# A change to a kernel

A Trainium2 kernel in raw Bass. Each change is traced through the code before it is run; then its result is given, and at the end why.

## The inputs

From the reference program:

~~~python
kernel_name = 'mk_cond_seq_d1_seqx_r2_a3c5b6'
~~~

The reference program's inputs, by name, type and shape:

~~~text
x: float32 [2, 2048, 576]
cond_1152: float32 [2, 576]
L0_cond_w_mod: float32 [576, 3456]
L0_cond_b_mod: float32 [3456]
L0_cond_w_qkv: float32 [576, 1728]
L0_cond_b_qkv: float32 [1728]
L0_cond_g_q: float32 [36]
L0_cond_g_k: float32 [36]
L0_cond_w_proj: float32 [576, 576]
L0_cond_b_proj: float32 [576]
L0_cond_w1: float32 [576, 2304]
L0_cond_b1: float32 [2304]
L0_cond_w2: float32 [2304, 576]
L0_cond_b2: float32 [576]
~~~

## The kernel

This version passes the check below. Parts that the changes do not touch are left out, as marked.

~~~python
import concourse.bass as bass
import numpy as np
from concourse import mybir
from collections import namedtuple
from contextlib import ExitStack
F32 = mybir.dt.float32
F32R = mybir.dt.float32r
F16 = mybir.dt.float16
BF16 = mybir.dt.bfloat16
I32 = mybir.dt.int32
ALU = mybir.AluOpType
ACT = mybir.ActivationFunctionType
# ... lines 13 to 15 left out
HD = H // NH
MLP = 4 * H
EPS = 1e-6
# ... lines 19 to 21 left out
KC = KF + 1
CH = 512
TPC = CH // P
NCH = N // CH
NT = N // P
GH = 4
NG = NH // GH
GW = GH * HD
QK = 2 * GH
# ... lines 31 to 38 left out
WS = 64.0
# ... lines 40 to 51 left out
class Start:
# ... lines 53 to 55 left out
    def __init__(self, nc, ctx, keep, place, ps, wq, xhi, x, c, w_mod, b_mod, w_qkv, b_qkv, g_q, g_k, b2, gates_dram):
        sb = lambda n, s, d, at: place("st_" + n, s, d, at)
        sem = lambda n: ctx.enter_context(nc.semaphore("st_" + n))
        self.nc, self.keep, self.ps, self.wq = nc, keep, ps, wq
# ... lines 60 to 75 left out
        later = self.later = [sb(f"later{g}", [P, QK, N // 2], F32, at) for g, at in ((2, 126720), (3, 75520))]
        self.word = [[t[:, i, N // 4:N // 4 + self.COLS] for i in range(self.SLICED)] for t in later]
        self.word_hi = [t[:, QK - 1, N // 4:N // 4 + self.COLS // 2].bitcast(F16) for t in later]
        self.lone = sb("lone", [P, 8], F32, 211040)
        self.lone_mean = sb("lone_mean", [P, 8], F32, 211072)
        self.c_loaded, self.small_loaded, self.b2_loaded = sem("c_loaded"), sem("small_loaded"), sem("b2_loaded")
        self.zeroed, self.exp_ready, self.silu_step, self.silu_ready = sem("zeroed"), sem("silu_exp"), sem("silu_step"), sem("silu_ready")
        self.gain_step, self.ident_zero, self.ident_done = sem("gain_step"), sem("ident_zero"), sem("ident_done")
        self.wm_loaded = [[sem(f"wm{s}_loaded{n}") for n in range(2)] for s in range(2)]
        self.rows_ready, self.rows_taken, self.turned, self.cols_ready = sem("rows_ready"), sem("rows_taken"), sem("turned"), sem("cols_ready")
        self.gates_ready, self.gates_stored = sem("gates_ready"), sem("gates_stored")
        self.mods_stored = sem("mods_stored")
        self.landed = [sem(f"landed{g}") for g in range(self.AHEAD)]
        self.blank, self.mean_ready, self.centred, self.high, self.low = sem("blank"), sem("mean"), sem("centred"), sem("high"), sem("low")
        self.ones_ready, self.stk_ready = sem("ones"), sem("stk_ready")
        self.w_loaded, self.w_sum, self.w_mean, self.w_centred, self.w_high, self.w_low = (
            sem("w_" + n) for n in ("loaded", "sum", "mean", "centred", "high", "low"))
# ... lines 93 to 159 left out
        nc, keep, gain2, bound = self.nc, self.keep, self.gain2, self.bound
# ... lines 161 to 170 left out
    def rows_of(self, pe, s):
        nc, vecs = self.nc, (2, 4)[s]
        tiles = ([self.wm_first[:, k, :] for k in range(KC)],
                 [self.wm_low[:, k, :] for k in range(3)] + [self.wm_mid[:, :], self.wm_tail[:, :]])[s]
        for k in range(KC):
# ... lines 176 to 180 left out
            for bank, c0, c1 in ((6, 0, 512), (7, 512, H)):
                for q in range(vecs):
                    last = nc.tensor.matmul(self.ps[32 * q:32 * q + 32, bank, 0:c1 - c0], self.sT[0:rows, k, :],
                                            tiles[k][0:rows, q * H + c0:q * H + c1], start=(k == 0), stop=(k == KC - 1))
# ... lines 185 to 197 left out
    def take_cols(self, act, s):
        act.wait_ge(self.turned, s + 1)
        vecs, cols = (2, 4)[s], self.keep.cols
        many = lambda ap, ks: ap.rearrange("p (k q b r) -> p q b k r", k=ks, q=vecs, b=B)[:, :, :, :, 0]
        parts = (((self.ps[:, 6, 0:64 * KC], 0, KC),), ((self.ps[:, 6, :], 0, KF), (self.ps[:, 7, 0:P], KF, KC)))[s]
        for v, add in ((0, 0.0), (1, 1.0)):
            for src, k0, k1 in parts:
                last = act.activation(cols[:, :, 2 * s + v, k0:k1], many(src, k1 - k0)[:, s + v, :, :], ACT.Copy, bias=add)
        last.then_inc(self.cols_ready, 1)
    def scale_gates(self, act, free):
        act.wait_ge(free, 3)
        act.wait_ge(self.rows_taken, 2)
        act.activation(self.gate_rows[:, 0, :], self.rows[1][:, 0:H], ACT.Copy, scale=1.0 / WS).then_inc(self.gates_ready, 1)
# ... lines 211 to 214 left out
    def centre(self, dve, g):
# ... lines 216 to 218 left out
        nc.vector.tensor_reduce(mean.rearrange("p (k e) -> p k e", e=8), whole, AX.X, ALU.add).then_inc(self.mean_ready, 1)
        dve.wait_ge(self.mean_ready, g + 1)
        nc.vector.scalar_tensor_tensor(out=whole, in0=bcast(mean.rearrange("p (k e) -> p k e", e=8), 3, HD), scalar=-1.0 / HD, in1=whole,
                                       op0=ALU.mult, op1=ALU.add).then_inc(self.centred, 1)
    def cut_high(self, act, g):
        st, cols = self.stage[g], self.group_cols(g)
        act.wait_ge(self.centred, g + 1)
        act.activation(self.wq[:, 0:KF, cols], st[:, 0:KF, :], ACT.Copy, scale=WS).then_inc(self.high, 1)
    def cut_high_tail(self, act, g):
        st, cols = self.stage[g], self.group_cols(g)
        if g:
            act.wait_ge(self.low, g)
        act.activation(self.wq[0:KT, 8, cols], st[0:KT, KF, :], ACT.Copy, scale=WS)
        act.activation(self.tails[KT:P], st[KT:P, KF, :], ACT.Copy, scale=WS)
        act.wait_ge(self.blank, 1)
        act.activation(self.wq[0:KT + 1, 9, cols], st[0:KT + 1, KC, :], ACT.Copy, scale=WS)
        act.activation(self.bias_hi[96:97], st[96:97, KC, :], ACT.Copy, scale=WS).then_inc(self.high, 1)
    def lower(self, out, src, hi):
        return self.nc.vector.scalar_tensor_tensor(out=out, in0=src, scalar=WS, in1=hi, op0=ALU.mult, op1=ALU.subtract)
    def cut_low(self, dve, g):
        st, cols, wq = self.stage[g], self.group_cols(g), self.wq
# ... lines 240 to 242 left out
        st, cols, wq = self.stage[g], self.group_cols(g), self.wq
        dve.wait_ge(self.high, 2 * g + 2)
        self.lower(wq[KT:P, 8, cols], st[KT:P, KF, :], self.tails[KT:P])
        self.lower(wq[96:97, 9, cols], st[96:97, KC, :], self.bias_hi[96:97]).then_inc(self.low, 1)
    def slice_at(self, G, u, late=0):
        return (G, u - 1 - late) if G in (0, 1) and isinstance(u, int) and 1 <= u - late <= self.SLICED else None
    def sum_word(self, dve, n, i):
        if n or i:
            dve.wait_ge(self.w_mean, n * self.SLICED + i)
        dve.wait_ge(self.w_loaded, 16 * 8 * (n + 1))
        self.nc.vector.tensor_reduce(self.lone[:, :], self.word[n][i][:, 0:2 * GW].rearrange("p (e d) -> p e d", d=HD), AX.X, ALU.add).then_inc(self.w_sum, 1)
    def centre_word(self, pool, n, i):
        m, heads = n * self.SLICED + i, self.word[n][i][:, 0:2 * GW].rearrange("p (e d) -> p e d", d=HD)
        pool.wait_ge(self.w_sum, m + 1)
        if m:
            pool.wait_ge(self.w_centred, m)
        pool.tensor_scalar(self.lone_mean[:, :], self.lone[:, :], 1.0 / HD, None, ALU.mult).then_inc(self.w_mean, 1)
        pool.wait_ge(self.w_mean, m + 1)
        pool.tensor_tensor(heads, heads, bcast(self.lone_mean[:, :], 2, HD), ALU.subtract).then_inc(self.w_centred, 1)
    def high_word(self, act, n, i):
        cols, word, wq = self.group_cols(self.AHEAD + n), self.word[n][i], self.wq
        act.wait_ge(self.w_centred, n * self.SLICED + i + 1)
        if i < KF:
            last = act.activation(wq[:, i, cols], word, ACT.Copy, scale=WS)
        elif i == KF:
            act.activation(wq[0:KT, 8, cols], word[0:KT], ACT.Copy, scale=WS)
            last = act.activation(self.word_hi[n][KT:P], word[KT:P], ACT.Copy, scale=WS)
        else:
            act.wait_ge(self.w_low, n * self.SLICED + i)
            act.activation(wq[0:KT + 1, 9, cols], word[0:KT + 1], ACT.Copy, scale=WS)
            last = act.activation(self.word_hi[n][96:97], word[96:97], ACT.Copy, scale=WS)
        last.then_inc(self.w_high, 1)
    def low_word(self, dve, n, i):
        cols, word, wq = self.group_cols(self.AHEAD + n), self.word[n][i], self.wq
        dve.wait_ge(self.w_high, n * self.SLICED + i + 1)
        if i < KF:
            last = self.lower(wq[:, KF + i, cols], word, wq[:, i, cols])
        elif i == KF:
            last = self.lower(wq[KT:P, 8, cols], word[KT:P], self.word_hi[n][KT:P])
        else:
            last = self.lower(wq[96:97, 9, cols], word[96:97], self.word_hi[n][96:97])
        last.then_inc(self.w_low, 1)
def split_products(xhi, xlo, w, tokens, cols, bias=True):
    for k in range(KF):
        yield xhi[:, k, tokens], w[:, k, cols]
        yield xhi[:, k, tokens], w[:, KF + k, cols]
        yield xlo[:, k, tokens], w[:, k, cols]
    yield xhi[:, KF, tokens], w[:, 8, cols]
    if bias:
        yield xlo[0:97, KF, tokens], w[0:97, 9, cols]
    else:
        yield xlo[:, KF, tokens], w[:, 8, cols]
def attention_mlp(nc, keep, place, x, c, w_mod, b_mod, w_qkv, b_qkv, g_q, g_k, b2, sums_dram, den_dram, rden_dram, mods_dram, out, halves,
                  w_proj, b_proj, w1, b1, w2, gates_dram):
    with ExitStack() as ctx:
        sem = lambda n: ctx.enter_context(nc.semaphore("at_" + n))
        xf = x.rearrange("b n h -> (b n) h")
        GROUPS = B * NG
        TILES = (GROUPS - 1) * NT
# ... lines 302 to 307 stand in the diff
        RAWS, STORED = 10, (4, 4, 2, 2, 2, 2)
        sb = lambda n, s, d, at: place("at_" + n, s, d, at)
        wq = sb("wq", [P, 10, 3 * H], F16, 0)
        xhi = sb("xhi", [P, KC, N], F16, 34560)
        xlo = sb("xlo", [P, KC, N], F16, 55040)
        qk_even = sb("qk_even", [P, QK, N], F16, 75520)
        v32 = sb("v32", [P, 2 * NT, GH, HD], F32, 108288)
        qk_odd = sb("qk_odd", [P, QK, N], F16, 126720)
        stk = sb("stk", [P, 2, TPC, QK, P], F16, 126720)
        sq = sb("sq", [P, TPC, 2 * GW], F32, 143104)
        xc = sb("xc", [P, 2, TPC, QK, HD], F32, 147712)
        p = sb("p", [P, NP, 2 * CH], F32, 159488)
        plo = sb("plo", [P, NP, 2 * CH], F32R, 175872)
        xin = sb("xin", [P, 2 * TPC, H], F32, 159488)
        y = sb("y", [P, TPC, KC * P], F32, 177920)
        aff = sb("aff", [P, 2, CH], F32, 188160)
        v16 = sb("v16", [P, 2, NT, VP], F16, 192256)
        vr = sb("vr", [P, 2, NT, RP], F32R, 196992)
        oT = sb("oT", [VW, CH], F32, 201856)
        tstk = sb("tstk", [P, QK, P], F16, 203904)
        txc = sb("txc", [P, QK, HD], F32, 205952)
        xy = sb("xy", [P, KC * P], F32, 207104)
        nmv = sb("nmv", [P, NT, 2], F32, 209664)
        nrstd = sb("nrstd", [P, 2, NT], F32, 209792)
        tssq = sb("tssq", [P, 2, QK], F32, 209920)
        diag = sb("diag", [P, P], F16, 209984)
        nmax = sb("nmax", [P, 1], F32, 210240)
        mv = sb("mv", [P, TPC, 2], F32, 210272)
        rstd = sb("rstd", [P, 2, TPC], F32, 210304)
        ssq = sb("ssq", [P, 2, 2, TPC * QK], F32, 210336)
        stats = sb("stats", [P, TPC, 2, 6], F32, 210848)
        nstats = stats[:, 0, :, :]
        pgate = keep.gate[:, 16:20]
        qkT = (qk_even, qk_odd)
        ps = ctx.enter_context(nc.psum_tensor("at_ps", [P, 8, 512], F32))
        mm_bank = lambda i: ps[:, i, :]
        acc = ps[:, 4:6, :].rearrange("p a n -> p (a n)")
        row_bank = lambda G: ps[:, 7 if G else 5, :]
        tile_pair = ps[:, 6:8, :].rearrange("p a n -> p (a n)")
        def tile_bank(X, c0, c1):
            return tile_pair[:, bass.ds((X % 2) * CH + c0, c1 - c0)]
        x_loaded = [sem("x_loaded0"), sem("x_loaded1")]
        stats_ready, mv_ready, var_ready, rstd_ready, y_ready = sem("stats"), sem("mv"), sem("var"), sem("rstd"), sem("y")
        xt_ready, aff_ready, xhi_ready, xlo_ready = sem("xt"), sem("aff"), sem("xhi"), sem("xlo")
        qkv_ready, raw_ready = sem("qkv"), sem("raw")
        sq_ready, ssq_ready, msq_ready, hrstd_ready = sem("sq"), sem("ssq"), sem("msq"), sem("hrstd")
        yn_ready, yg_ready, high_ready, low_ready = sem("yn"), sem("yg"), sem("high"), sem("low")
        tq_stored = [sem(f"tq_stored{n}") for n in range(len(STORED))]
        scores_ready, exp_done, plo_ready, pv_done = sem("scores"), sem("exp"), sem("plo"), sem("pv")
        oT_ready, oT_stored = sem("oT"), sem("oT_stored")
        t_mm, t_sq, t_ssq, t_msq, t_rstd, t_yn, t_yg, t_high, t_low, t_stored = (
            sem("t_" + n) for n in ("mm", "sq", "ssq", "msq", "rstd", "yn", "yg", "high", "low", "stored"))
        n_loaded, n_stats, n_mv, n_var, n_rstd = (sem("n_" + n) for n in ("loaded", "stats", "mv", "var", "rstd"))
        n_rows, n_hole, n_scaled, n_hat, n_hi, n_lo, n_turned = (
            sem("n_" + n) for n in ("rows", "hole", "scaled", "hat", "hi", "lo", "turned"))
        w_loaded, w_high, w_low, w_stored = sem("w_loaded"), sem("w_high"), sem("w_low"), sem("w_stored")
        SLICED = NG
        SLICES = Mlp.SLICES
# ... lines 366 to 370 left out
        vh_ready, head_ready, first_head = sem("vh"), sem("head"), sem("first_head")
        g_scores, g_max, g_diag, g_row, g_done = sem("g_scores"), sem("g_max"), sem("g_diag"), sem("g_row"), sem("g_done")
# ... lines 373 to 391 left out
        def _(sp):
            def load_x(t):
                if t >= 2:
                    sp.wait_ge(y_ready, t - 1)
                sp.dma_start(xin[:, (t % 2) * TPC:(t % 2 + 1) * TPC, :],
                             xf[t * CH:(t + 1) * CH, :].rearrange("(i p) n -> p i n", p=P)).then_inc(x_loaded[t % 2], 16)
            def turn_heads(m):
                t, i0, i1, _, n = PARTS[m]
                sp.wait_ge(low_ready, m + 1)
                sp.wait_ge(high_ready, 2 * m + 2)
                for i in range(i0, i1):
# ... lines 403 to 415 left out
            start.load_b2(sp, y_ready)
# ... lines 417 to 424 left out
            for stored, tiles in zip(tq_stored, STORED):
                sp.wait_ge(stored, 16 * tiles)
# ... lines 427 to 481 left out
                if 0 <= i < SLICES:
                    src, half, r0, cols = slices[i]
                    n = src.shape[0]
                    sp.wait_ge(w_low, i + 1)
                    for h, part in enumerate((word_hi, word_lo)):
                        sp.dma_start(half[h, r0:r0 + n, cols].rearrange("p (a n) -> p a n", a=2), part[0:n]).then_inc(w_stored, 16)
                if G == GROUPS - 2 and u == rest.DEN_IN:
                    rest.load_den(sp, 0)
                if G == GROUPS - 2 and u == UNITS - 1:
                    rest.store_rden(sp, 0)
                if G == GROUPS - 1:
                    if u == 0:
                        sp.wait_ge(w_stored, 32 * SLICES + 32)
                    rest.sync_early(sp, u)
                if r is not None:
                    sp.wait_ge(n_lo, r + 2)
                    if r + 1 not in (HAT_FIRST[2], NT):
                        load_hat(r + 1)
                    for part, whole in ((hat_hi, xhi), (hat_lo, xlo)):
                        sp.dma_start_transpose(whole[:, :, r * P:(r + 1) * P], part[hat_in(G, u)[2]]).then_inc(n_turned, 16)
            for G in range(GROUPS):
                for u in range(UNITS):
                    unit(G, u)
            store_sums(GROUPS - 1, UNITS - 1)
            sp.wait_ge(oT_stored, OS * (GROUPS * UNITS + OT))
            rest.sync(sp)
        @block.gpsimd
        def _(pool):
            gate = lambda n: pool.tensor_tensor(pgate[:, n:n + 1], keep.eps[:, 0:1], keep.eps[:, 0:1], ALU.add)
            def head(Hh):
                part, h = (Hh // GH) % 2, Hh % GH
                v = v32[:, part * NT:(part + 1) * NT, h, :]
                pool.wait_ge(pv_done, max(Hh - 1, 0) * NCH * STEPS + 1)
                gate(0)
                pool.tensor_copy(vr[:, Hh % 2, :, 0:HD], v)
                pool.tensor_copy(v16[:, Hh % 2, :, 0:HD], v).then_inc(vh_ready, 1)
                pool.wait_ge(vh_ready, Hh)
                gate(1)
                pool.tensor_tensor(v16[:, Hh % 2, :, RW:VW], v, v16[:, Hh % 2, :, 0:HD], ALU.subtract).then_inc(head_ready, 1)
            def head_of(n, t0, t1):
                v, tiles = v32[:, t0:t1, 0, :], slice(t0, t1)
                pool.wait_ge(raw_ready, RAWS if t1 == NT else 2 * t1 // TPC)
                gate(2)
                pool.tensor_copy(vr[:, 0, tiles, 0:HD], v)
                pool.tensor_copy(v16[:, 0, tiles, 0:HD], v).then_inc(first_head, 1)
                pool.wait_ge(first_head, 2 * n + 1)
                gate(1)
                pool.tensor_tensor(v16[:, 0, tiles, RW:VW], v, v16[:, 0, tiles, 0:HD], ALU.subtract).then_inc(first_head, 1)
            def tile_power(X):
                if X in EPS_BY_POOL:
                    pool.wait_ge(t_ssq, X + 1)
                    pool.tensor_tensor(tssq[:, 1, :], tssq[:, 0, :], keep.head_eps[:, 0:QK], ALU.add).then_inc(t_msq, 1)
                pool.wait_ge(t_msq, X + 1)
                pool.tensor_tensor(tssq[:, 1, :], tssq[:, 1, :], keep.power[:, 0:QK], ALU.pow).then_inc(t_rstd, 1)
            def rstd_of(t):
                pool.wait_ge(mv_ready, t + 1)
                pool.tensor_tensor(rstd[:, 0, :], mv[:, :, 1], keep.eps[:, 0:TPC], ALU.add).then_inc(var_ready, 1)
                pool.wait_ge(var_ready, t + 1)
                pool.tensor_tensor(rstd[:, 1, :], rstd[:, 0, :], keep.power[:, 0:TPC], ALU.pow).then_inc(rstd_ready, 1)
# ... lines 541 to 549 stand in the diff
            pool.memset(keep.power[:, :], -0.5)
            pool.memset(keep.eps[:, :], EPS)
            pool.memset(keep.head_eps[:, :], HD * EPS * WS * WS)
            pool.memset(keep.ones16[:, :], 1.0).then_inc(start.ident_zero, 1)
            pool.wait_ge(start.ident_zero, 3)
            for m in (keep.ident, keep.ident16):
                last = pool.affine_select(out=m[:, :], in_=m[:, :], compare_op=ALU.not_equal, fill=1.0,
                                          base=0, pattern=[[-1, P]], channel_multiplier=1)
            last.then_inc(start.ident_done, 1)
            rstd_of(0)
# ... lines 560 to 566 stand in the diff
            pool.memset(v16[:, :, :, HD:HD + 1], 1.0)
            pool.memset(vr[:, :, :, HD:HD + 1].bitcast(F32), 1.0).then_inc(start.ones_ready, 1)
            rstd_of(3)
            pool.wait_ge(start.rows_ready, 2)
            for a in range(2):
                pool.memset(stk[:, a, :, 0:GH, 0:1], 0.0)
                pool.memset(stk[:, a, :, GH:QK, 0:1], 1.0)
                pool.memset(stk[:, a, :, :, SW:P], 0.0).then_inc(start.stk_ready, 1)
            power(1)
            head_of(0, 0, NT // 2)
            for m in range(2, len(PARTS)):
                power(m)
            tile_power(0)
            head_of(1, NT // 2, NT)
            for U in range(GROUPS * UNITS):
                G, u = U // UNITS, U % UNITS
                if U == RSTD_IN * UNITS:
                    pool.wait_ge(n_mv, NT + 1)
                    pool.tensor_tensor(nrstd[:, 0, :], nmv[:, :, 1], keep.eps[:, 0:1].broadcast_to([P, NT]), ALU.add).then_inc(n_var, 1)
                    pool.wait_ge(n_var, 1)
                    pool.tensor_tensor(nrstd[:, 1, :], nrstd[:, 0, :], keep.power[:, 0:NT], ALU.pow).then_inc(n_rstd, 1)
                if (G in HAT_GROUPS and u == 0) or (G == HATS_IN and u == LATE_FROM):
                    n = 2 if G > HATS_IN else int(u == LATE_FROM)
                    pool.wait_ge(n_rows, 16 * (1, 3, 4)[n])
                    if n < 2:
                        pool.memset(hat_lo[n][:, H:KC * P], 1.0)
                    pool.tensor_scalar(scale_row[n], scale_row[n], 1.0, None, ALU.add).then_inc(n_hole, 1)
                if U + 1 < TILES:
                    tile_power(U + 1)
                if start.slice_at(G, u):
                    start.centre_word(pool, *start.slice_at(G, u))
                if G == GROUPS - 1:
                    rest.gpsimd_early(pool, u)
                if u % NCH == 2 and U // NCH + 1 < B * NH:
                    head(U // NCH + 1)
            rest.gpsimd(pool)
        @block.scalar
        def _(act):
            def tile_high(X):
                act.wait_ge(t_yg, X + 1)
                act.wait_ge(t_stored, 16 * X + 16)
                act.copy(tstk[:, :, 1:1 + HD], txc[:, :, :]).then_inc(t_high, 1)
            def tile_high_again():
                act.copy(tstk[:, 0:GH, 1 + 2 * HD:SW], txc[:, 0:GH, :])
                act.copy(tstk[:, GH:QK, 1 + HD:1 + 2 * HD], txc[:, GH:QK, :]).then_inc(t_high, 1)
            def tile_v(X, row):
                act.wait_ge(t_mm, X + 1)
                act.activation(v32[:, bass.ds(row, 1), :, :].rearrange("p a h d -> p (a h d)"), tile_bank(X, 2 * GW, 3 * GW),
                               ACT.Copy, scale=1.0 / WS)
            def tile_square(X):
                act.wait_ge(t_low, X + 1)
                act.wait_ge(t_high, 2 * X + 1)
                act.activation(txc[:, :, :].rearrange("p e d -> p (e d)"), tile_bank(X, 0, 2 * GW), ACT.Square).then_inc(t_sq, 1)
            def keep_oT(U):
                act.wait_ge(pv_done, U * STEPS + 1)
                act.wait_ge(oT_stored, (U + 1) * OS)
                act.copy(oT[:, :], acc[0:VW, bass.ds(((U + 1) % 2) * CH, CH)]).then_inc(oT_ready, 1)
            def hat_high(n, r):
# ... lines 625 to 628 left out
            def word_high(i):
                act.wait_ge(w_loaded, 16 * i + 16)
                act.wait_ge(w_stored, 32 * i + 32)
                act.activation(word_hi, word, ACT.Copy, scale=WS).then_inc(w_high, 1)
            def unit(G, u, sliced=False):
# ... lines 634 to 636 left out
                X = U + 1
# ... lines 638 to 682 left out
            def raw(n):
                t, i0, i1 = (n // 2, 2 * (n % 2), 2 * (n % 2) + 2) if n < RAWS - TPC else (NCH - 1, n - RAWS + TPC, n - RAWS + TPC + 1)
                act.wait_ge(qkv_ready, n + 1)
                if t >= 2 and i0 == 0:
                    act.wait_ge(low_ready, t - 1)
                    act.wait_ge(high_ready, 2 * t - 2)
                act.copy(xc[:, t % 2, i0:i1, :, :].rearrange("p i e d -> p i (e d)"), ps[:, i0:i1, 0:2 * GW])
                act.activation(v32[:, t * TPC + i0:t * TPC + i1, :, :].rearrange("p i h d -> p i (h d)"),
                               ps[:, i0:i1, 2 * GW:3 * GW], ACT.Copy, scale=1.0 / WS).then_inc(raw_ready, 1)
            def square(m):
                t, i0, i1, raws, _ = PARTS[m]
                act.wait_ge(raw_ready, raws)
                if m:
                    act.wait_ge(ssq_ready, m)
                act.activation(sq[:, i0:i1, :], xc[:, t % 2, i0:i1, :, :].rearrange("p i e d -> p i (e d)"), ACT.Square).then_inc(sq_ready, 1)
            def high(m):
                t, i0, i1 = PARTS[m][0:3]
# ... lines 700 to 704 left out
                part, heads = stk[:, t % 2, i0:i1, :, :], xc[:, t % 2, i0:i1, :, :]
                act.copy(part[:, :, :, 1:1 + HD], heads).then_inc(high_ready, 1)
                act.copy(part[:, :, 0:GH, 1 + 2 * HD:SW], heads[:, :, 0:GH, :])
                act.copy(part[:, :, GH:QK, 1 + HD:1 + 2 * HD], heads[:, :, GH:QK, :]).then_inc(high_ready, 1)
# ... lines 709 to 738 left out
            start.scale_gates(act, y_ready)
# ... lines 740 to 794 left out
        def _(dve):
            def tile_sum(X):
                dve.wait_ge(t_sq, X + 1)
                nc.vector.tensor_reduce(tssq[:, 0, :], txc[:, :, :], AX.X, ALU.add).then_inc(t_ssq, 1)
                if isinstance(X, int) and X in EPS_BY_POOL:
                    return
                dve.wait_ge(t_ssq, X + 1)
                nc.vector.tensor_scalar_add(tssq[:, 1, :], tssq[:, 0, :], HD * EPS * WS * WS).then_inc(t_msq, 1)
            def tile_normal(X):
                dve.wait_ge(t_rstd, X + 1)
                nc.vector.scalar_tensor_tensor(out=txc[:, :, :], in0=tile_bank(X, 0, 2 * GW).rearrange("p (e d) -> p e d", e=QK), scalar=HD ** 0.5,
# ... lines 806 to 813 left out
            def word_lower(i):
                dve.wait_ge(w_high, i + 1)
                nc.vector.scalar_tensor_tensor(out=word_lo, in0=word, scalar=WS, in1=word_hi, op0=ALU.mult, op1=ALU.subtract).then_inc(w_low, 1)
# ... lines 817 to 830 left out
            def hat_shifted(n, r):
                dve.wait_ge(n_scaled, r + 1)
                nc.vector.scalar_tensor_tensor(out=halved(xy[:, 0:H]), in0=halved(xy[:, 0:H]), scalar=nrstd[:, 1, r:r + 1], in1=shift_row[n],
                                               op0=ALU.mult, op1=ALU.add).then_inc(n_hat, 1)
# ... lines 835 to 837 left out
            def unit(G, u, sliced=False):
# ... lines 839 to 841 left out
                X = U + 1
                tail, fresh = G < GROUPS - 1, G < GROUPS - 2 or (G == GROUPS - 2 and not at_end)
                for s in range(STEPS):
# ... lines 845 to 852 left out
                    if s == 4 and start.slice_at(G, u):
                        start.sum_word(dve, *start.slice_at(G, u))
                    if s == 5 and start.slice_at(G, u, 1):
                        start.low_word(dve, *start.slice_at(G, u, 1))
                    if fresh and s == 4:
                        tile_sum(X)
                    r = stats_row(G, u, s)
                    if r is not None and s % 4 == 0:
                        dve.wait_ge(n_loaded, 16 * r + 16)
                        for h in range(2):
                            last = nc.vector.bn_stats(nstats[:, h, :], xy[:, h * HALF:(h + 1) * HALF])
                        last.then_inc(n_stats, 1)
                    if r is not None and s % 4 == 1:
                        dve.wait_ge(n_stats, r + 1)
                        nc.vector.bn_aggr(nmv[:, r, :], nstats.rearrange("p a b -> p (a b)")).then_inc(n_mv, 1)
                    if hat_in(G, u):
                        phase, r, area = hat_in(G, u)
                        if phase == 0 and s == 1:
                            hat_scaled(area, r)
                        if phase == 0 and s == 3:
                            hat_shifted(area, r)
                        if phase == 1 and s == 1:
                            hat_lower(area, r)
                        if phase == 1 and s == 6:
                            hat_scaled(area, r + 1)
                        if phase == 2 and s == 1:
                            hat_shifted(area, r + 1)
                        if phase == 2 and s == 5:
                            hat_lower(area, r + 1)
                    if sliced and s == 5:
                        word_lower(U - SLICED * UNITS)
                    if G == GROUPS - 2 and isinstance(u, int) and u == rest.INVERT_IN and s == 5:
                        rest.invert_den(dve, 0)
                    if G == GROUPS - 1:
                        rest.vector_early(dve, u, s)
            nc.vector.memset(start.cT[KT:P, KF, :], 0.0).then_inc(start.zeroed, 1)
            nc.vector.memset(wq[KT:P, 9, :], 0.0).then_inc(start.blank, 1)
            nc.vector.memset(xlo[KT:P, KF, :], 1.0)
            nc.vector.memset(tstk[:, 0:GH, 0:1], 0.0)
            nc.vector.memset(tstk[:, GH:QK, 0:1], 1.0)
            nc.vector.memset(tstk[:, :, SW:P], 0.0)
            for n, (s_, credit) in enumerate(((exp_done, 2), (pv_done, 1), (oT_ready, OT), (oT_stored, OS * OT), (g_max, 1),
                                               (t_stored, 16), (t_high, 1), (t_yn, 1), (t_low, 1), (n_mv, 1), (n_lo, 1), (n_turned, 32))):
                nc.vector.memset(keep.gate[:, n:n + 1], 0.0).then_inc(s_, credit)
            nc.vector.memset(keep.gate[:, 22:23], 0.0).then_inc(w_stored, 32)
            rest.credits()
            def stats_of(t):
                dve.wait_ge(x_loaded[t % 2], 16 * (t // 2 + 1))
                if t:
                    dve.wait_ge(mv_ready, t)
                    dve.wait_ge(y_ready, t)
                nc.vector.memset(keep.gate[:, 23:24], 0.0)
                for i in range(TPC):
                    for h in range(2):
                        last = nc.vector.bn_stats(stats[:, i, h, :], xin[:, (t % 2) * TPC + i, h * HALF:(h + 1) * HALF])
                last.then_inc(stats_ready, 1)
                dve.wait_ge(stats_ready, t + 1)
                nc.vector.memset(keep.gate[:, 20:21], 0.0)
# ... lines 911 to 925 stand in the diff
                nc.vector.tensor_tensor(xlo[0:rows, k, t * CH:(t + 1) * CH], aff[0:rows, n % 2, :],
                                        xhi[0:rows, k, t * CH:(t + 1) * CH], ALU.subtract).then_inc(xlo_ready, 1)
            def sum_of(m):
# ... lines 929 to 934 stand in the diff
                heads = xc[:, t % 2, i0:i1, :, :].rearrange("p i e d -> p (i e) d")
                nc.vector.scalar_tensor_tensor(out=heads, in0=heads, scalar=HD ** 0.5, in1=bcast(ssq[:, t % 2, 1, i0 * QK:i1 * QK], 2, HD),
                                               op0=ALU.mult, op1=ALU.mult).then_inc(yn_ready, 1)
                dve.wait_ge(yn_ready, m + 1)
                queries = xc[:, t % 2, i0:i1, 0:GH, :]
                nc.vector.tensor_tensor(queries, queries, bcast(bcast(keep.gain[:, :], 1, GH), 1, i1 - i0), ALU.mult).then_inc(yg_ready, 1)
            def low(m):
                t, i0, i1 = PARTS[m][0:3]
                part = stk[:, t % 2, i0:i1, :, :]
                dve.wait_ge(high_ready, 2 * m + 1)
                for e, at in ((0, 1 + HD), (GH, 1 + 2 * HD)):
                    last = nc.vector.tensor_tensor(part[:, :, e:e + GH, at:at + HD], xc[:, t % 2, i0:i1, e:e + GH, :],
                                                   part[:, :, e:e + GH, 1:1 + HD], ALU.subtract)
                last.then_inc(low_ready, 1)
            start.silu(dve)
            stats_of(0)
            start.centre(dve, 0)
            normalise(0)
# ... lines 953 to 961 stand in the diff
            low_x(1, 1)
            stats_of(2)
            low_x(1, 2)
            low_x(1, 3)
            low_x(1, 4)
            normalise(2)
            sum_of(0)
            stats_of(3)
            low_x(2, 0)
            low_x(2, 1)
            start.cut_low(dve, 1)
            start.cut_low_tail(dve, 1)
            low_x(2, 2)
            low_x(2, 3)
            low_x(2, 4)
            normalise(3)
            normal(0)
            sum_of(1)
            low(0)
            start.bias_gate(dve)
            low_x(3, 0)
            low_x(3, 1)
            low_x(3, 2)
            low_x(3, 3)
            sum_of(2)
            low_x(3, 4)
            normal(1)
            sum_of(3)
            normal(2)
            low(1)
            sum_of(4)
            normal(3)
            sum_of(5)
            low(2)
            normal(4)
            sum_of(6)
            low(3)
            normal(5)
            sum_of(7)
# ... lines 1001 to 1011 stand in the diff
                    with dve.Fori(0, GH * NT) as n:
                        g, h, i = G * GH * NT + n, n // NT, n % NT
                        dve.wait_ge(g_scores, g + 1)
                        nc.vector.tensor_reduce(nmax[:, 0:1], ps[:, 0:NCH, :].rearrange("p a n -> p (a n)"), AX.X, ALU.max,
                                                negate=True).then_inc(g_max, 1)
                        dve.wait_ge(g_max, g + 2)
                        nc.vector.tensor_scalar(diag[:, :], keep.ident16[:, :], nmax[:, 0:1], None, ALU.mult).then_inc(g_diag, 1)
                        dve.wait_ge(g_row, g + 1)
                        nc.vector.tensor_copy(qkT[G % 2][0:1, bass.ds(h, 1), bass.ds(i * P, P)].rearrange("p a n -> p (a n)"),
                                              row_bank(G)[0:1, 0:P]).then_inc(g_done, 1)
                    dve.nop()
                sliced = min(max(SLICES - (G - SLICED) * UNITS, 0), UNITS) if G >= SLICED else 0
                if G <= HAT_GROUPS[1] or G == GROUPS - 1:
                    for u in range(UNITS - 1):
                        unit(G, u)
                elif sliced in (0, UNITS):
                    with dve.Fori(0, UNITS - 1) as u:
                        unit(G, u, sliced > 0)
                else:
                    with dve.Fori(0, sliced) as u:
                        unit(G, u, True)
                    for u in range(sliced, UNITS - 1):
                        unit(G, u)
                unit(G, UNITS - 1, sliced == UNITS)
            rest.vector(dve)
        @block.tensor
        def _(pe):
            def scores(G, U, h, qc, s):
                pe.wait_ge(exp_done, U * STEPS + s + 1)
                qk = qkT[G % 2]
                for a in range(2):
                    last = nc.tensor.matmul(ps[:, 2 * (s % 2) + a, :], qk[0:SW, GH + h, (2 * s + a) * P:(2 * s + a + 1) * P],
                                            qk[0:SW, h, bass.ds(qc * CH, CH)], start=True, stop=True)
                last.then_inc(scores_ready, 1)
            def sums(U, h, s):
                pe.wait_ge(plo_ready, U * STEPS + s + 1)
                for a in range(2):
                    high = p[:, s % NP, a * CH:(a + 1) * CH].bitcast(BF16).rearrange("p (n t) -> p n t", t=2)[:, :, 1]
                    nc.tensor.matmul(acc[0:VW, bass.ds((U % 2) * CH, CH)],
                                     v16[:, h % 2, 2 * s + a, 0:VW], high,
                                     start=(s == 0 and a == 0), stop=False, skip_group_check=True)
                    last = nc.tensor.matmul(acc[0:RW, bass.ds((U % 2) * CH, CH)],
                                            vr[:, h % 2, 2 * s + a, 0:RW],
                                            plo[:, s % NP, a * CH:(a + 1) * CH],
                                            start=False, stop=(s == STEPS - 1 and a == 1), skip_group_check=True)
                last.then_inc(pv_done, 1)
            def tile_products(X, t, G, some):
                ops = list(split_products(xhi, xlo, wq, bass.ds(t * P, P), slice(None)))
                g = G % NG
                if some.start == 0:
                    if isinstance(t, int) and t == 0 and G in (1, 2, 3):
                        pe.wait_ge(*((start.low, 2) if G == 1 else (start.w_low, start.SLICED * (G - 1))))
                    if not isinstance(X, int) or X >= 2:
                        pe.wait_ge(t_yn, X)
                    if G == NG:
                        pe.wait_ge(n_turned, 32 * t + 64)
                for n in some:
                    l, rhs = ops[n]
# ... lines 1070 to 1073 left out
            def turn(t, ks):
                for k in ks:
                    n = t * KC + k
                    if k == 0:
                        pe.wait_ge(y_ready, t + 1)
# ... lines 1079 to 1175 left out
            for G in range(GROUPS):
                with pe.If(pe_unsafe > 0):
                    with pe.Fori(0, GH * NT) as n:
                        g, h, i = G * GH * NT + n, n // NT, n % NT
                        if G == 0:
                            pe.wait_ge(raw_ready, RAWS)
                            for stored, tiles in zip(tq_stored, STORED):
                                pe.wait_ge(stored, 16 * tiles)
# ... lines 1184 to 1219 left out
class Mlp:
# ... lines 1221 to 1237 left out
    def __init__(self, nc, ctx, keep, place, ps, ends, x, sums_dram, den_dram, rden_dram, out, halves, b1, gates_dram):
        sb = lambda n, s, d, at: place("ml_" + n, s, d, at)
        sem = lambda n: ctx.enter_context(nc.semaphore("ml_" + n))
        self.nc, self.keep, self.ps, self.ends = nc, keep, ps, ends
# ... lines 1242 to 1267 left out
        self.held_loaded, self.x_loaded, self.stored = [sem("held_loaded0"), sem("held_loaded1")], sem("x_loaded"), sem("stored")
        self.den_loaded, self.rden_ready, self.rden_stored = sem("den_loaded"), sem("rden"), sem("rden_stored")
        self.added, self.o_ready, self.ohi_ready, self.olo_ready = sem("added"), sem("o"), sem("ohi"), sem("olo")
        self.pair_ready, self.pair_taken, self.x1_ready = sem("pair"), sem("pair_taken"), sem("x1r")
        self.stats_ready, self.mv_ready, self.var_ready, self.rstd_ready, self.y_ready, self.x1b_ready = (
            sem("stats"), sem("mv"), sem("var"), sem("rstd"), sem("y"), sem("x1b"))
        self.xt_ready, self.aff_ready, self.xhi_ready, self.xlo_ready = (
            sem("xt"), sem("aff"), sem("xhi"), sem("xlo"))
        self.up_ready, self.gelu_done, self.hhi_ready, self.hlo_ready, self.out_ready = (
            sem("up"), sem("gelu"), sem("hhi"), sem("hlo"), sem("outr"))
        self.gates_loaded, self.b1_loaded = sem("gates_loaded"), sem("b1_loaded")
        self.blank, self.wp_loaded, self.w1_loaded, self.w2_loaded = sem("blank"), sem("wp_loaded"), sem("w1_loaded"), sem("w2_loaded")
        self.first_stats, self.first_mv, self.first_var, self.first_rstd, self.first_y = (
            sem("first_stats"), sem("first_mv"), sem("first_var"), sem("first_rstd"), sem("first_y"))
# ... lines 1282 to 1384 left out
        last = self.CHUNKS - 1
# ... lines 1386 to 1389 left out
    def gpsimd_early(self, pool, u):
# ... lines 1391 to 1393 left out
        if u in self.NORMAL_IN:
            i = self.NORMAL_IN[u]
            pool.wait_ge(self.first_mv, i + 1)
            pool.tensor_tensor(self.rstd[:, 0, i:i + 1], self.mv[:, i, 1:2], self.keep.eps[:, 0:1], ALU.add).then_inc(self.first_var, 1)
            pool.wait_ge(self.first_var, i + 1)
            pool.tensor_tensor(self.rstd[:, 1, i:i + 1], self.rstd[:, 0, i:i + 1], self.keep.power[:, 0:1], ALU.pow).then_inc(self.first_rstd, 1)
    def gpsimd(self, pool):
        pool.wait_ge(self.gates_loaded, 16)
        for J in range(self.CHUNKS):
            if J:
                pool.wait_ge(self.mv_ready, J)
                pool.tensor_tensor(self.rstd[:, 0, :], self.mv[:, :, 1], self.keep.eps[:, 0:TPC], ALU.add).then_inc(self.var_ready, 1)
# ... lines 1406 to 1409 left out
            pool.wait_ge(self.y_ready, J + 1)
            for i in range(TPC):
                row = self.x1[:, (J % 2) * TPC + i, :]
                last = pool.tensor_tensor(row, row, self.gates[:, J // NCH, 2, :], ALU.add)
# ... lines 1414 to 1434 left out
    def scalar(self, act):
        def gelu(J, f):
# ... lines 1437 to 1439 left out
            act.activation(self.g32[:, f % 2, :], self.up_bank(f), ACT.Gelu_apprx_tanh, bias=self.b1col[:, f:f + 1],
                           scale=1.0 / WS).then_inc(self.gelu_done, 1)
# ... lines 1442 to 1451 left out
    def add_o(self, dve, J, k):
        dve.wait_ge(self.held_loaded[k % 2], 16 * (self.per_chunk[k % 2] * J + self.so_far[k]))
        self.nc.vector.tensor_tensor(self.total(k), self.total(k), self.slot[:, k % 2, 1, :], ALU.add).then_inc(self.added, 1)
# ... lines 1455 to 1464 left out
    def vector_early(self, dve, u, s):
# ... lines 1466 to 1481 left out
        if u in self.NORMAL_IN:
# ... lines 1483 to 1493 left out
            if s == 5:
# ... lines 1495 to 1499 left out
                if i == TPC - 1:
                    last.then_inc(self.y_ready, 1)
        if u == self.TURN_IN and s in self.LOW_X_AT:
            self.low_x(dve, 0, self.LOW_X_AT[s])
        if u == self.TURN_IN + 1 and s == 0:
            self.low_x(dve, 0, KF)
# ... lines 1506 to 1509 left out
    def add_part(self, dve, J, i, r, after):
        row = self.x1[:, (J % 2) * TPC + i, :]
        dve.wait_ge(self.pair_taken, r + 1)
        self.nc.vector.tensor_tensor(row, row, self.part[:, i % 2, :], ALU.add).then_inc(after, 1)
    def low_x(self, dve, J, k):
        dve.wait_ge(self.xhi_ready, J * KC + k + 1)
        self.nc.vector.tensor_tensor(self.xlo[:, k, :], self.aff[:, k % 2, :], self.xhi[:, k, :], ALU.subtract).then_inc(self.xlo_ready, 1)
    def vector(self, dve):
        nc, keep = self.nc, self.keep
# ... lines 1519 to 1521 left out
        def last_residual(J, i, r):
            for half in range(2):
# ... lines 1524 to 1528 left out
                nc.vector.tensor_tensor(row, row, part, ALU.add).then_inc(self.out_ready, 1)
        def project(J, r0):
# ... lines 1531 to 1550 left out
            last.then_inc(self.y_ready, 1)
# ... lines 1552 to 1557 left out
        def down(J, r0, turn):
            dve.wait_ge(self.x1b_ready, J + 1)
            for i in range(TPC):
# ... lines 1561 to 1564 left out
                if turn:
                    for k in self.WITH_DOWN[i]:
                        self.low_x(dve, J + 1, k)
# ... lines 1568 to 1583 left out
    def turn_y(self, pe, J, ks):
        pe.wait_ge(self.y_ready, J + 1)
# ... lines 1586 to 1614 left out
        nc, keep, ends = self.nc, self.keep, self.ends
# ... lines 1616 to 1691 left out
class Keep:
    def __init__(self, ctx, nc):
# ... lines 1694 to 1696 left out
        self.power = sb("power", [P, TPC * QK], F32)
        self.eps = sb("eps", [P, TPC], F32)
        self.head_eps = sb("head_eps", [P, TPC * QK], F32)
# ... lines 1700 to 1703 left out
        self.cols = sb("cols", [P, B, 4, KC], F32)
def dit_block(nc, x, c, w_mod, b_mod, w_qkv, b_qkv, g_q, g_k, w_proj, b_proj, w1, b1, w2, b2, out, o_dram, gates_dram):
# ... lines 1706 to 1712 left out
    with ExitStack() as ctx:
        keep = Keep(ctx, nc)
        def place(name, shape, dtype, at):
            with ExitStack() as one:
                if at:
                    one.enter_context(nc.sbuf_tensor(name + "_below", [P, at // 4], F32))
                return one.enter_context(nc.sbuf_tensor(name, shape, dtype))
# ... lines 1720 to 1738 left out
~~~

## The check

Each version is built for the chip and then run in the instruction-level simulator with its race detector on. The run must end, and the outputs must be finite and agree with the reference within bounds. A version can fail by a data race, a semaphore race, a deadlock, NaN or inf, wrong values, a read of memory that it has not written, or a refusal by the build. The simulator fills memory that was never written with NaN and refuses most reads of bytes that still belong to an earlier tile. The race detector takes semaphore waits and drains, with what follows from them, as order. Queue order serves between TensorE's matmuls and transposes, except in the row-tile case below; on another engine it does not order a compute instruction's write after an earlier compute instruction's read, whatever the distance. It also counts as data races, when nothing orders them, two engines on one PSUM bank and 32-partition quadrant, reads included; two matmuls from different row tiles of one tiling mode into one bank and quadrant; and two Pool instructions in which different Q7 cores both read or both write the same 16 partitions, the cores being counted from each operand's start partition. A wait on an engine's compute instruction covers its earlier compute instructions. Most reads of SBUF or PSUM bytes last written under another tensor's name are refused, padding included.

## Change 1, to the kernel above

~~~diff
--- before.py
+++ after.py
@@ -302,6 +302,8 @@
         STATS_IN, RSTD_IN, HATS_IN = NG - 4, NG - 3, NG - 2
         LATE_FROM = 9
         HOLE = 11 * P
+        SINGLES_FROM = 4
+        single_msq = sem('single_msq')
         EPS_BY_POOL = range(UNITS // 2 + 2, UNITS + 2)
         HAT_GROUPS, HAT_FIRST, HAT_TRIPLES, HAT_SPLIT = (HATS_IN, HATS_IN + 1), (0, 6, 10), (5, 3), 3
         PARTS = ((0, 0, 4, 2, 0), (1, 0, 4, 4, 1), (2, 0, 2, 5, 2), (2, 2, 4, 6, 3), (3, 0, 1, 7, 4), (3, 1, 2, 8, 4), (3, 2, 3, 9, 5), (3, 3, 4, 10, 5))
@@ -541,9 +543,12 @@
             def power(m):
                 t, i0, i1 = PARTS[m][0:3]
                 cols = slice(i0 * QK, i1 * QK)
-                pool.wait_ge(ssq_ready, m + 1)
-                pool.tensor_tensor(ssq[:, t % 2, 1, cols], ssq[:, t % 2, 0, cols], keep.head_eps[:, cols], ALU.add).then_inc(msq_ready, 1)
-                pool.wait_ge(msq_ready, m + 1)
+                if m < SINGLES_FROM:
+                    pool.wait_ge(ssq_ready, m + 1)
+                    pool.tensor_tensor(ssq[:, t % 2, 1, cols], ssq[:, t % 2, 0, cols], keep.head_eps[:, cols], ALU.add).then_inc(msq_ready, 1)
+                    pool.wait_ge(msq_ready, m + 1)
+                else:
+                    pool.wait_ge(single_msq, m - SINGLES_FROM + 1)
                 pool.tensor_tensor(ssq[:, t % 2, 1, cols], ssq[:, t % 2, 1, cols], keep.power[:, cols], ALU.pow).then_inc(hrstd_ready, 1)
             pool.memset(keep.ident[:, :], 0.0).then_inc(start.ident_zero, 1)
             pool.memset(keep.ident16[:, :], 0.0).then_inc(start.ident_zero, 1)
@@ -560,7 +565,8 @@
             for k in range(KC):
                 pool.wait_ge(aff_ready, k + 1)
                 pool.tensor_copy(xhi[:, k, 0:CH], aff[:, k % 2, :]).then_inc(xhi_ready, 1)
-            rstd_of(1)
+                if k == 1:
+                    rstd_of(1)
             rstd_of(2)
             power(0)
             pool.wait_ge(start.low, 2)
@@ -911,15 +917,16 @@
                 for i in range(TPC):
                     last = nc.vector.bn_aggr(mv[:, i, :], stats[:, i, :, :].rearrange("p a b -> p (a b)"))
                 last.then_inc(mv_ready, 1)
-            def normalise(t):
+            def normalise(t, tiles=range(TPC)):
                 dve.wait_ge(rstd_ready, t + 1)
                 if t:
                     dve.wait_ge(xt_ready, t * KC)
-                for i in range(TPC):
+                for i in tiles:
                     for c0, c1, at in ((0, H, 0), (KF * P, H, H)):
                         last = nc.vector.tensor_scalar(y[:, i, at:at + c1 - c0], xin[:, (t % 2) * TPC + i, c0:c1], mv[:, i, 0:1],
                                                        rstd[:, 1, i:i + 1], ALU.subtract, ALU.mult)
-                last.then_inc(y_ready, 1)
+                if TPC - 1 in tiles:
+                    last.then_inc(y_ready, 1)
             def low_x(t, k):
                 n, rows = t * KC + k, P if k < KF else KT
                 dve.wait_ge(xhi_ready, n + 1)
@@ -929,6 +936,9 @@
                 t, i0, i1 = PARTS[m][0:3]
                 dve.wait_ge(sq_ready, m + 1)
                 nc.vector.tensor_reduce(ssq[:, t % 2, 0, i0 * QK:i1 * QK], sq[:, i0:i1, :].rearrange("p i (e d) -> p i e d", e=QK), AX.X, ALU.add).then_inc(ssq_ready, 1)
+                if m >= SINGLES_FROM:
+                    dve.wait_ge(ssq_ready, m + 1)
+                    nc.vector.tensor_scalar_add(ssq[:, t % 2, 1, i0 * QK:i1 * QK], ssq[:, t % 2, 0, i0 * QK:i1 * QK], HD * EPS * WS * WS).then_inc(single_msq, 1)
             def normal(m):
                 t, i0, i1 = PARTS[m][0:3]
                 dve.wait_ge(hrstd_ready, m + 1)
@@ -953,9 +963,14 @@
             start.cut_low(dve, 0)
             start.cut_low_tail(dve, 0)
             stats_of(1)
-            for k in range(KC):
-                low_x(0, k)
-            normalise(1)
+            low_x(0, 0)
+            low_x(0, 1)
+            normalise(1, (0, 1))
+            low_x(0, 2)
+            normalise(1, (2,))
+            low_x(0, 3)
+            low_x(0, 4)
+            normalise(1, (3,))
             start.centre(dve, 1)
             start.gains(dve)
             low_x(1, 0)
@@ -1001,11 +1016,11 @@
             low(4)
             normal(6)
             low(5)
-            tile_sum(0)
             dve.wait_ge(start.gain_step, 4)
             dve_unsafe = dve.value_load(keep.unsafe[0:1, 0:1], min_val=0, max_val=1)
             normal(7)
             low(6)
+            tile_sum(0)
             low(7)
             for G in range(GROUPS):
                 with dve.If(dve_unsafe > 0):
~~~

### Trace

1. Hunks in order.
 - a) `SINGLES_FROM = 4` and one new semaphore `at_single_msq`.
 - b) Pool `power(m)`: for m >= 4 the wait on `ssq_ready`, the add into `ssq[:, t % 2, 1, cols]` and the `msq_ready` pair go, and a wait on `single_msq` comes in.
 - c) Pool: `rstd_of(1)` moves into the `xhi` copy loop, after k = 1.
 - d) DVE `normalise` gains `tiles`; `y_ready` is incremented only when tile 3 is in it.
 - e) DVE `sum_of(m)`: for m >= 4 a wait on `ssq_ready` and a `tensor_scalar_add` into plane 1 of `ssq`.
 - f) DVE: `low_x(0, k)` is interleaved with parts of `normalise(1)`.
 - g) DVE: `tile_sum(0)` moves behind `normal(7)` and `low(6)`.

2. Hunk a. `sem` is defined at the head of the `with` block, before this line. Does the extra semaphore pass the 256 per core given by the Trainium skill's overview, of which some are reserved? The printed lists give 36 in Start, about 67 in `attention_mlp` and about 40 in Mlp. The total is near 145, below the 256 on the core, of which some are reserved; it likely fits. The name `single_msq` occurs nowhere else.

3. Hunks b and e, counts. PARTS has 8 entries. For m = 4, 5, 6, 7 DVE increments `single_msq` to 1, 2, 3, 4, and Pool waits for m - 3 = 1, 2, 3, 4. DVE calls `sum_of` 4, 5, 6, 7 in that order, and Pool runs `power(2)` to `power(7)` in that order. `msq_ready` now reaches 4, and its last printed wait is m + 1 = 4 at m = 3. All increments of `single_msq` come from one engine, each in sequence.

4. Does the new add read a finished sum? `tensor_reduce(...).then_inc(ssq_ready, 1)` is followed by `dve.wait_ge(ssq_ready, m + 1)`. The increment is attached to the reduce, so the read after write is ordered even though both run on VectorE. The Trainium skill's VectorE page warns that the DRAIN alone is not enough; here the semaphore is present.

5. Does the new write overtake an earlier reader? Parts 4 to 7 have t = 3, slot 1, with columns 0:8, 8:16, 16:24 and 24:32. The earlier user of slot 1 is part 1 (t = 1, columns 0:32). Its plane 1 is written by Pool's pow and read by `normal(1)` as `in1`. `normal(1)` ends its first multiply with `then_inc(yn_ready, 1)` and then does `dve.wait_ge(yn_ready, m + 1)`. `sum_of(4)` comes after `normal(1)`, so that read is finished, and Pool's write is covered by the `hrstd_ready` wait in `normal(1)`. `sum_of(3)` and `normal(2)` work in slot 0. Closed.

6. Plane 0 of slot 1 at m = 4: its old reader is Pool's add of `power(1)`. Pool's pow follows it through `msq_ready`, and `normal(1)` waited for `hrstd_ready`. Ordered. For m >= 4 Pool no longer reads plane 0. Its pow reads and writes plane 1 after `single_msq`, and `normal(m)` still waits for `hrstd_ready, m + 1`. The value added, `HD * EPS * WS * WS`, is what `keep.head_eps` holds. Operands are fp32 SBUF on VectorE with an immediate, the form that `tile_sum` uses.

7. Does the new add let ACT run into anything? ACT `square(m)` waits on `ssq_ready, m` to rewrite `sq`; the add does not touch `sq`, and `ssq_ready` still means that the reduce is done.

8. Hunk c: can Pool now stop for ever? After k = 0 and 1, `xhi_ready` is 2 and Pool waits for `mv_ready` 2. That comes from `stats_of(1)`, which follows `cut_low(0)` and `cut_low_tail(0)` on DVE. `stats_of(1)` waits for `x_loaded[1]`, `mv_ready` 1 and `y_ready` 1. `load_x(1)` has no wait, and `normalise(0)` gives the last. The cuts wait for ACT's `high`. The aff lines of ACT are left out, but in the earlier order low_x(0, 0) stood behind these cuts too. With two `aff` slots, item 2 cannot be written before `low_x(0, 0)` has read item 0, so ACT's high steps cannot stand behind item 2. Pool has already served items 0 and 1.

9. Does the early `rstd_of(1)` overwrite `rstd` while `normalise(0)` reads it? `mv_ready` 2 is raised after DVE passed `dve.wait_ge(y_ready, t)` with t = 1, so `normalise(0)` is complete. For `rstd[:, 0, :]`, Pool's own earlier pow read must be done too: `normalise(0)` waited for `rstd_ready` 1, carried by that pow. Ordered. `rstd_of(2)` waits for `mv_ready` 3, which `stats_of(2)` raises after `y_ready` 2.

10. Hunks d and f: `normalise(1, (0, 1))` waits for `rstd_ready` 2 and `xt_ready` 5, with only `low_x(0, 0)` and `low_x(0, 1)` done. Can the fifth turn of chunk 0 finish? `xlo_ready` is 2 and `xhi_ready` is 2, so `aff` items 2 and 3 may be written over items 0 and 1. The PE waits for the turn's PSUM space are left out. With two banks, turn 4 needs item 2 taken; with one bank it needs item 3 taken. Both are reachable. Item 4 needs `xlo_ready` 3 but is not needed for `xt_ready` 5. Pool's stop in `rstd_of(1)` withholds `xhi` items 2 to 4 only until `mv_ready` 2, which is already behind DVE. No cycle on the printed lines.

11. Could an ACT or PE instruction ahead of those items want a later DVE step? In the earlier order all of `low_x(0, k)` came before `normalise(1)` and `centre(1)`, so nothing ahead of items 2 to 4 can wait on these. A PE wait for `xlo_ready` above 2 ahead of turn 4 would matter, but the products of chunk 0 need all turns, so one there has no printed ground.

12. Signal count of `y_ready`: calls with (0, 1), (2,) and (3,) give one increment, on tile 3's second write; full calls give one each. Chunk totals stay 1, 2, 3, 4. A wait on the last instruction covers DVE's earlier tiles. `low_x(0, 4)` is still in front of it, so `y_ready` 2 still implies `xlo_ready` 5 and, through its wait, `xhi_ready` 5. Writes to `y` before `xt_ready` 5 do not occur in any part. `xin` slot 1 and `mv` are rewritten only after `y_ready` 2.

13. Hunk g: `tile_sum(0)` waits for `t_sq` 1 from `tile_square(0)` and raises `t_ssq` and `t_msq`. Pool's `tile_power(0)` follows `power(7)`, and 0 is not in `EPS_BY_POOL`. `normal(7)` needs `hrstd_ready` 8 from `power(7)`, which stands before `tile_power(0)`. `low(6)` needs `high_ready` 13, ACT's high after `yg_ready` 7. Would ACT first need tile 0's sum? Its next uses of tile 0, `tile_high`, wait for `t_yg`, a DVE product of the tile's later normalisation. Pool's `head_of(1)` is delayed, but `first_head` serves the attention sums, which come after the heads are turned. No cycle appears.

14. `txc` is rewritten only after `t_rstd` by DVE, which depends on `tile_sum(0)`. The move opens no overwrite. The value loaded into `dve_unsafe` is independent of it.

15. Weighing: no certain fault is found. The riskiest access is DVE's new write of `ssq[:, 1, 1, 0:8]`, closed by `dve.wait_ge(yn_ready, m + 1)` in `normal(1)`. The riskiest wait is `xt_ready` 5 after two `low_x`, which the two `aff` slots allow; the remaining doubt is the omitted PE and ACT order. The forecast is that the version passes.

Verdict before the run: it passes the check (chance of passing: 88 in 100).

### Result

The version passed the check. It also gave the right result on a Trainium2 chip.

## Why change 1 passed

A near version failed with a semaphore race:

~~~text
SemaphoreRace: DVE (I-6876) increments semaphore 115:at_msq from 4 to 5 and is not ordered after Pool (I-1868)'s wait for it >= 4, which can be met by Pool (I-1866) (incremented it to 4) and also by this update: on hardware the wait may pass after either.
~~~

From that version to this one:

~~~diff
--- before.py
+++ after.py
@@ -304,4 +304,5 @@
         HOLE = 11 * P
         SINGLES_FROM = 4
+        single_msq = sem('single_msq')
         EPS_BY_POOL = range(UNITS // 2 + 2, UNITS + 2)
         HAT_GROUPS, HAT_FIRST, HAT_TRIPLES, HAT_SPLIT = (HATS_IN, HATS_IN + 1), (0, 6, 10), (5, 3), 3
@@ -546,5 +547,7 @@
                     pool.wait_ge(ssq_ready, m + 1)
                     pool.tensor_tensor(ssq[:, t % 2, 1, cols], ssq[:, t % 2, 0, cols], keep.head_eps[:, cols], ALU.add).then_inc(msq_ready, 1)
-                pool.wait_ge(msq_ready, m + 1)
+                    pool.wait_ge(msq_ready, m + 1)
+                else:
+                    pool.wait_ge(single_msq, m - SINGLES_FROM + 1)
                 pool.tensor_tensor(ssq[:, t % 2, 1, cols], ssq[:, t % 2, 1, cols], keep.power[:, cols], ALU.pow).then_inc(hrstd_ready, 1)
             pool.memset(keep.ident[:, :], 0.0).then_inc(start.ident_zero, 1)
@@ -936,5 +939,5 @@
                 if m >= SINGLES_FROM:
                     dve.wait_ge(ssq_ready, m + 1)
-                    nc.vector.tensor_scalar_add(ssq[:, t % 2, 1, i0 * QK:i1 * QK], ssq[:, t % 2, 0, i0 * QK:i1 * QK], HD * EPS * WS * WS).then_inc(msq_ready, 1)
+                    nc.vector.tensor_scalar_add(ssq[:, t % 2, 1, i0 * QK:i1 * QK], ssq[:, t % 2, 0, i0 * QK:i1 * QK], HD * EPS * WS * WS).then_inc(single_msq, 1)
             def normal(m):
                 t, i0, i1 = PARTS[m][0:3]
~~~

The change could most easily have broken where the single-tile parts get their epsilon added on DVE instead of Pool. DVE's `sum_of(4)` stands behind `normal(2)`, which waits only for `hrstd_ready` 3, from `power(2)`. `normal(3)`, whose wait for `hrstd_ready` 4 would cover `power(3)`, comes after `sum_of(4)`. Nothing printed therefore orders DVE's add for m = 4 after Pool's wait in `power(3)` or after the Pool add that this wait counts.

In the near version that add ended in `.then_inc(msq_ready, 1)`. The message fits: Pool (I-1868) waits for `at_msq` >= 4, Pool (I-1866) raises it to 4, and DVE (I-6876) raises it from 4 to 5. If DVE's increment came first, the wait could pass before Pool's own add for m = 3 had finished, and the pow could read an unfinished sum.

Here `.then_inc(single_msq, 1)` and `pool.wait_ge(single_msq, m - SINGLES_FROM + 1)` separate the counts. Pool alone raises `msq_ready` to 4; DVE alone raises `single_msq` to 4. The deciding rule is that an increment which a wait did not count, but which could also meet that wait, must be ordered after that wait or after the increments that it counted; the message reports an increment without such an order. The data stays ordered by DVE's wait for `ssq_ready` before the add and by `dve.wait_ge(yn_ready, m + 1)` in `normal(1)`. The near version on a chip: not run.

The trace in hindsight. The forecast was right. Step 3 decided it: "All increments of `single_msq` come from one engine", and `msq_ready` ends at 4. It did not note that `sum_of(4)` is unordered with `power(3)`, the reason the separate semaphore is needed.

Step 14 is false in "`txc` is rewritten only after `t_rstd` by DVE": ACT's `tile_square` writes `txc` too, behind `t_low` and `t_high`. For tile 1 that wait is `t_low` 2, so the conclusion likely holds.

Steps 8, 10, 11 and 13 rested on left-out ACT or PE lines; the pass settles their deadlock doubts for this build, and the chip run gave the right result.

To carry over. When part of a semaphore's increments moves to another engine, check that each new increment is ordered after every earlier wait it could meet, or after the increments which that wait counts; if neither holds, a separate semaphore raised by that engine alone keeps the counts apart.
